# A change to a kernel

A Trainium2 kernel in Tile for eight cores. Each change is traced through the code before it is run; then its result is given, and at the end why.

## The inputs

From the reference program:

~~~python
kernel_name = 'mk_conv_attn_hybrid_d2_conv_nhwc384_r4_77bb5d'
~~~

The reference program's inputs, by name, type and shape, before any split over the cores:

~~~text
x: bfloat16 [8, 32, 32, 96]
L0_conv_Wg: bfloat16 [96, 8]
L0_conv_bg: bfloat16 [8]
L0_conv_W1: bfloat16 [8, 96, 384]
L0_conv_b1: bfloat16 [8, 384]
L0_conv_W2: bfloat16 [8, 384, 96]
L0_conv_b2: bfloat16 [8, 96]
L1_attn_w_attn: bfloat16 [288, 96]
L1_attn_b_attn: bfloat16 [288]
L1_attn_w_proj: bfloat16 [96, 96]
L1_attn_b_proj: bfloat16 [96]
L1_ffn_gate_w: bfloat16 [96, 4]
L1_ffn_gate_b: bfloat16 [4]
L1_ffn_w1: bfloat16 [4, 96, 384]
L1_ffn_b1: bfloat16 [4, 384]
L1_ffn_w2: bfloat16 [4, 384, 96]
L1_ffn_b2: bfloat16 [4, 96]
~~~

## The kernel

This version passes the check below.

~~~python
from contextlib import ExitStack
from concourse import bass, mybir
from concourse.masks import make_identity
from concourse.libnrt import PhysicalAddress, get_dma_mask_from_physical, logical_to_physical_core_id
BF = mybir.dt.bfloat16
F32 = mybir.dt.float32
ACTF = mybir.ActivationFunctionType
ALU = mybir.AluOpType
AX = mybir.AxisListType.X
ENG = mybir.EngineType
def input_shard_spec():
    return {"x": (("core_a", "core_b", "hbm"), None, None, None)}
def kernel(tc, ins, outs):
    nc = tc.nc
    out = outs[0]
    P = 128
    D = 96
    HID = 384
    C = 8
    NE0 = 8
    NE1 = 4
    H = 6
    ins = {k: v[tuple(slice(None) for _ in v.shape)] for k, v in ins.items()}
    out = out[tuple(slice(None) for _ in out.shape)]
    with (
        tc.tile_pool(name="w", bufs=1) as wp,
        tc.tile_pool(name="work", bufs=2) as work,
        tc.tile_pool(name="hbuf", bufs=6) as hp,
        tc.tile_pool(name="pbig", bufs=2, space=bass.MemoryType.PSUM) as pbig,
        tc.tile_pool(name="py", bufs=3, space=bass.MemoryType.PSUM) as py,
        tc.tile_pool(name="psm", bufs=1, space=bass.MemoryType.PSUM) as psm,
        tc.manual_schedule(engines={ENG.Activation, ENG.DVE}),
    ):
        def sm(shape, dt=F32, name="sm"):
            return psm.tile(shape, dt, tag="sm", name=name)
        def yb(shape, dt=F32, name="yb"):
            return py.tile(shape, dt, tag="yb", name=name)
        def mm(o, lhsT, rhs, start=True, stop=True, **kw):
            return nc.tensor.matmul(o, lhsT, rhs, start=start, stop=stop, **kw)
        def blockmask(nblk, per, name):
            t = wp.tile([nblk * per, nblk, D], BF, name=name)
            nc.gpsimd.memset(t[:].rearrange("p a b -> p (a b)").bitcast(F32), 1.0019378662109375)
            nc.gpsimd.affine_select(
                out=t[:], in_=t[:], compare_op=ALU.is_ge, fill=0.0, base=0,
                pattern=[[-per, nblk], [0, D]], channel_multiplier=1,
            )
            nc.gpsimd.affine_select(
                out=t[:], in_=t[:], compare_op=ALU.is_ge, fill=0.0, base=per - 1,
                pattern=[[per, nblk], [0, D]], channel_multiplier=-1,
            )
            return t
        def ones_rows(t, eng):
            eng.memset(t[D : t.shape[0], :].bitcast(F32), 1.0019378662109375)
        x_tok = wp.tile([P, C, D], BF, name="x_tok")
        xf = ins["x"].rearrange("b h w d -> (b h w) d")
        for i, eng in enumerate((nc.sync, nc.scalar)):
            eng.dma_start(
                out=x_tok[:, 4 * i : 4 * i + 4, :].rearrange("p (a c) d -> p a c d", a=2),
                in_=xf[512 * i : 512 * i + 512].rearrange("(a p c) d -> p a c d", a=2, c=2),
            )
        w1 = wp.tile([P, NE0, HID], BF, name="w1")
        w1v = ins["L0_conv_W1"].rearrange("e d f -> d e f")
        ones = wp.tile([P, 1], BF, name="ones")
        nc.vector.memset(ones[:], 1.0)
        tbl = wp.tile([P, 1], BF, name="tbl")
        mhalf = wp.tile([P, 8], F32, name="mhalf")
        nc.vector.memset(mhalf[:], -0.5)
        g3 = wp.tile([D, 32, 3], F32, name="g3")
        nc.vector.memset(g3[:], 1.0 / 3072.0)
        nc.vector.memset(w1[D:P].rearrange("p e f -> p (e f)").bitcast(F32), 0.0)
        nc.scalar.dma_start(out=w1[D : D + 1, :, :], in_=ins["L0_conv_b1"].unsqueeze(0))
        wg0 = wp.tile([D + 1, NE0], BF, name="wg0")
        nc.scalar.dma_start(out=wg0[0:D, :], in_=ins["L0_conv_Wg"][:, :])
        nc.sync.dma_start(out=w1[0:D, 0:2, :], in_=w1v[:, 0:2, :])
        nc.scalar.dma_start(out=wg0[D : D + 1, :], in_=ins["L0_conv_bg"].unsqueeze(0))
        nc.scalar.activation(tbl[:], ones[:], ACTF.Gelu)
        w2 = wp.tile([P, NE0, 3, D], BF, name="w2")
        w2v = ins["L0_conv_W2"].rearrange("e (p g) o -> p e g o", g=3)
        nc.scalar.dma_start(out=w2[:, 0:4], in_=w2v[:, 0:4])
        nc.sync.dma_start(out=w1[0:D, 2:8, :], in_=w1v[:, 2:8, :])
        nc.sync.dma_start(out=w2[:, 4:8], in_=w2v[:, 4:8])
        wat = wp.tile([D, 4, D], BF, name="wat")
        nc.sync.dma_start(out=wat[:, 0:3, :], in_=ins["L1_attn_w_attn"].rearrange("(s r) d -> r s d", s=3))
        nc.sync.dma_start(out=wat[:, 3, :], in_=ins["L1_attn_w_proj"][:, :])
        b2r = wp.tile([C * NE0, D], BF, name="b2r")
        nc.sync.dma_start(
            out=b2r[:], in_=ins["L0_conv_b2"].unsqueeze(0).to_broadcast([C, NE0, D])
        )
        waT = wp.tile([D + 1, 4, D], BF, name="waT")
        nc.sync.dma_start(out=waT[D : D + 1, 0:3, :], in_=ins["L1_attn_b_attn"].rearrange("(o s r) -> o s r", o=1, s=3))
        nc.sync.dma_start(out=waT[D : D + 1, 3, :], in_=ins["L1_attn_b_proj"].unsqueeze(0))
        wg1 = wp.tile([D + 1, NE1], BF, name="wg1")
        nc.sync.dma_start(out=wg1[0:D, :], in_=ins["L1_ffn_gate_w"][:, :])
        nc.sync.dma_start(out=wg1[D : D + 1, :], in_=ins["L1_ffn_gate_b"].unsqueeze(0))
        xnT = wp.tile([P, C * P], BF, name="xnT")
        ones_rows(xnT, nc.vector)
        x2T = wp.tile([P, C * P], BF, name="x2T")
        f1 = wp.tile([P, NE1, HID], BF, name="f1")
        nc.vector.memset(f1[D:P].rearrange("p e f -> p (e f)").bitcast(F32), 0.0)
        nc.sync.dma_start(out=f1[0:D, :, :], in_=ins["L1_ffn_w1"].rearrange("e d f -> d e f"))
        nc.sync.dma_start(out=f1[D : D + 1, :, :], in_=ins["L1_ffn_b1"].unsqueeze(0))
        f2 = wp.tile([P, NE1, 3, D], BF, name="f2")
        nc.sync.dma_start(out=f2[:], in_=ins["L1_ffn_w2"].rearrange("e (p g) o -> p e g o", g=3))
        fb2r = wp.tile([4 * NE1, D], BF, name="fb2r")
        nc.sync.dma_start(
            out=fb2r[:], in_=ins["L1_ffn_b2"].unsqueeze(0).to_broadcast([4, NE1, D])
        )
        ones_rows(x2T, nc.vector)
        ident = wp.tile([P, P], BF, name="ident")
        make_identity(nc, ident[:])
        nc.gpsimd.affine_select(
            out=g3[:], in_=g3[:], compare_op=ALU.is_ge, fill=0.0, base=0,
            pattern=[[-3, 32], [0, 3]], channel_multiplier=1,
        )
        nc.gpsimd.affine_select(
            out=g3[:], in_=g3[:], compare_op=ALU.is_ge, fill=0.0, base=2,
            pattern=[[3, 32], [0, 3]], channel_multiplier=-1,
        )
        b2blk = blockmask(C, NE0, "b2blk")
        fb2blk = blockmask(4, NE1, "fb2blk")
        warm = yb([P, 512], F32, "warm")
        for _ in range(5):
            mm(warm[:], ones[:].to_broadcast([P, P]), ones[:].to_broadcast([P, 512]))
        gram = sm([D, D + 1], F32, "gram")
        for i in range(8):
            xc = x_tok[:, i, :]
            mm(gram[:, 0:D], xc, xc, start=(i == 0), stop=(i == 7), skip_group_check=True)
            mm(gram[:, D : D + 1], xc, ones[:], start=False, stop=(i == 7), skip_group_check=True)
        xT_ps = yb([D, C * P], BF, "xT_ps")
        for i in range(8):
            nc.tensor.transpose(xT_ps[:, i * P : (i + 1) * P], x_tok[:, i, :], ident[:])
        junk = work.tile([D, D], F32, name="junk")
        st = work.tile([D, 3], F32, name="st")
        nc.vector.scalar_tensor_tensor(
            out=junk[:], in0=gram[:, 0:D], scalar=1.0, in1=ident[0:D, 0:D],
            op0=ALU.mult, op1=ALU.mult, accum_out=st[:, 1:2],
        )
        nc.vector.tensor_copy(out=st[:, 0:1], in_=gram[:, D : D + 1])
        nc.vector.tensor_scalar(out=st[:, 2:3], in0=gram[:, D : D + 1], scalar1=-1.0, scalar2=None, op0=ALU.mult)
        ones2 = wp.tile([P, 1], BF, name="ones2")
        nc.vector.tensor_copy(out=ones2[0:D], in_=st[:, 0:1])
        nc.vector.memset(ones2[:], 1.0)
        gst_ps = sm([D, 3], F32, "gst_ps")
        mm(gst_ps[:], g3[:].rearrange("p a b -> p (a b)"), st[:])
        for _ in range(4):
            mm(warm[:], ones2[:].to_broadcast([P, P]), ones2[:].to_broadcast([P, 512]))
        gst = work.tile([D, 3], F32, name="gst")
        nc.vector.tensor_copy(out=gst[:], in_=gst_ps[:])
        gvar = work.tile([D, 2], F32, name="gvar")
        nc.vector.scalar_tensor_tensor(
            out=gvar[:, 0:1], in0=gst[:, 0:1], scalar=gst[:, 2:3], in1=gst[:, 1:2],
            op0=ALU.mult, op1=ALU.add,
        )
        nc.vector.tensor_scalar(
            out=gvar[:, 0:1], in0=gvar[:, 0:1], scalar1=0.0, scalar2=1e-5, op0=ALU.max, op1=ALU.add
        )
        nc.gpsimd.tensor_tensor(out=gvar[:, 1:2], in0=gvar[:, 0:1], in1=mhalf[:D, 0:1], op=ALU.pow)
        for hf in range(2):
            hs = slice(hf * 512, hf * 512 + 512)
            nc.vector.tensor_scalar(
                out=xnT[0:D, hs], in0=xT_ps[:, hs], scalar1=gst[:, 2:3], scalar2=gvar[:, 1:2],
                op0=ALU.add, op1=ALU.mult,
            )
        nc.vector.tensor_tensor(
            out=b2blk[:], in0=b2blk[:], in1=b2r[:].unsqueeze(1).to_broadcast([C * NE0, C, D]), op=ALU.mult
        )
        xlT = wp.tile([D + 1, C * P], BF, name="xlT")
        yT = wp.tile([D + 1, C * P], BF, name="yT")
        va = wp.tile([P, C, H, 17], BF, name="va")
        wqk = wp.tile([D + 1, 2, P], BF, name="wqk")
        cbias = wp.tile([P, P], BF, name="cbias")
        kz = wp.tile([P, H, C * P], BF, name="kz")
        hmask = wp.tile([P, H], F32, name="hmask")
        nc.gpsimd.memset(hmask[:], 1.0)
        nc.gpsimd.affine_select(
            out=hmask[:], in_=hmask[:], compare_op=ALU.is_ge, fill=0.0, base=0, pattern=[[-17, H]], channel_multiplier=1,
        )
        nc.gpsimd.affine_select(
            out=hmask[:], in_=hmask[:], compare_op=ALU.is_ge, fill=0.0, base=16, pattern=[[17, H]], channel_multiplier=-1,
        )
        ones_rows(xlT, nc.gpsimd)
        nc.gpsimd.memset(va[:, :, :, 16:17], 1.0)
        nc.gpsimd.memset(wqk[:], 0.0)
        nc.gpsimd.memset(wqk[D : D + 1, 1, 0 : 17 * H].rearrange("p (h d) -> p h d", d=17)[:, :, 0:1], 1.0)
        nc.gpsimd.memset(cbias[:], 0.0)
        nc.gpsimd.affine_select(
            out=cbias[:], in_=cbias[:], compare_op=ALU.is_ge, fill=-1.0e30, base=0,
            pattern=[[1, P]], channel_multiplier=-1,
        )
        nc.gpsimd.memset(kz[:, 0:3].rearrange("p h t -> p (h t)").bitcast(F32), 0.0)
        nc.gpsimd.memset(kz[:, 3:6].rearrange("p h t -> p (h t)").bitcast(F32), 0.0)
        ones_rows(yT, nc.gpsimd)
        lgpad = {}
        for c0, n in ((0, 4), (4, 2), (6, 2)):
            lgpad[c0] = wp.tile([P, n, 8], F32, name="lgpad%d" % c0)
            nc.gpsimd.memset(lgpad[c0][:], -3.0e38)
        acc = wp.tile([P, C, D], F32, name="acc")
        o_sb = wp.tile([P, C, D], BF, name="o_sb")
        gates = {"f": wp.tile([P, C, NE1], F32, name="gf")}
        def top2(lg, nch, E, name):
            m1 = work.tile([P, nch], F32, name=name + "m1")
            nc.vector.tensor_reduce(out=m1[:], in_=lg[:], axis=AX, op=ALU.max)
            l2 = work.tile([P, nch, E], F32, name=name + "l2")
            nc.vector.tensor_tensor(
                out=l2[:], in0=lg[:], in1=m1[:].unsqueeze(2).to_broadcast([P, nch, E]), op=ALU.is_ge
            )
            nc.vector.scalar_tensor_tensor(
                out=l2[:], in0=l2[:], scalar=-3.0e38, in1=lg[:], op0=ALU.mult, op1=ALU.add
            )
            m2 = work.tile([P, nch], F32, name=name + "m2")
            nc.vector.tensor_reduce(out=m2[:], in_=l2[:], axis=AX, op=ALU.max)
            mask = work.tile([P, nch, E], F32, name=name + "mask")
            nc.vector.tensor_tensor(
                out=mask[:], in0=lg[:], in1=m2[:].unsqueeze(2).to_broadcast([P, nch, E]), op=ALU.is_ge
            )
            return m1, m2, mask
        def conv_gates():
            lp = sm([P, C, NE0], F32, "lp")
            for c in range(C):
                mm(lp[:, c, :], xnT[0 : D + 1, c * P : (c + 1) * P], wg0[:])
            lg = work.tile([P, C, NE0], F32, name="clg")
            nc.vector.tensor_copy(out=lg[:], in_=lp[:])
            m1, m2, mask = top2(lg, C, NE0, "c")
            s = work.tile([P, C], F32, name="cs")
            nc.vector.tensor_tensor(out=s[:], in0=m1[:], in1=m2[:], op=ALU.add)
            d = work.tile([P, C, NE0], F32, name="cd")
            nc.vector.scalar_tensor_tensor(
                out=d[:], in0=s[:].unsqueeze(2).to_broadcast([P, C, NE0]), scalar=-0.5, in1=lg[:],
                op0=ALU.mult, op1=ALU.add,
            )
            yield
            t = work.tile([P, C, NE0], F32, name="ct")
            nc.scalar.activation(t[:], d[:], ACTF.Tanh)
            nc.vector.tensor_scalar(out=t[:], in0=t[:], scalar1=0.5, scalar2=0.5, op0=ALU.mult, op1=ALU.add)
            g = work.tile([P, C, NE0], F32, name="cg")
            nc.vector.tensor_tensor(out=g[:], in0=t[:], in1=mask[:], op=ALU.mult)
            gates["c"] = g
        def conv_bias():
            g = gates["c"]
            gb = work.tile([P, C * NE0], BF, name="cgb")
            nc.vector.tensor_copy(out=gb[:], in_=g[:].rearrange("p c e -> p (c e)"))
            gp = sm([C * NE0, P], BF, "gp")
            nc.tensor.transpose(gp[:], gb[:], ident[:])
            gT = work.tile([C * NE0, P], BF, name="cgT")
            nc.vector.tensor_copy(out=gT[:], in_=gp[:])
            gates["bc"] = bc = wp.tile([P, C, D], F32, name="bc")
            for hf in range(2):
                hs = slice(hf * 4, hf * 4 + 4)
                ap = sm([P, 4, D], F32, "ap")
                mm(ap[:], gT[:], b2blk[:, hs, :])
                yield 1
                nc.vector.tensor_tensor(out=bc[:, hs], in0=ap[:], in1=x_tok[:, hs], op=ALU.add)
        def wprep():
            wtp = sm([D, 4, D], BF, "wtp")
            for s in range(4):
                nc.tensor.transpose(wtp[:, s, :], wat[:, s, :], ident[:D, :D])
            nc.vector.tensor_tensor(
                out=fb2blk[:], in0=fb2blk[:], in1=fb2r[:].unsqueeze(1).to_broadcast([4 * NE1, 4, D]), op=ALU.mult
            )
            nc.vector.tensor_copy(out=waT[0:D], in_=wtp[:])
            wv = waT[:, 0:2, :].rearrange("p s (h d) -> p s h d", d=16)
            wo = wqk[:, :, 0 : 17 * H].rearrange("p s (h d) -> p s h d", d=17)
            nc.vector.tensor_scalar(
                out=wo[:, 0, :, 1:17], in0=wv[:, 0], scalar1=0.25, scalar2=None, op0=ALU.mult
            )
            nc.vector.tensor_copy(out=wo[:, 1, :, 1:17], in_=wv[:, 1])
            yield 1
        SAFE = (72.0 / (97.0 * 0.25)) ** 4
        def guard():
            hd16 = wp.tile([D, H, 16], BF, name="hd16")
            nc.gpsimd.memset(hd16[:], 1.0)
            nc.gpsimd.affine_select(
                out=hd16[:], in_=hd16[:], compare_op=ALU.is_ge, fill=0.0, base=0,
                pattern=[[-16, H], [0, 16]], channel_multiplier=1,
            )
            nc.gpsimd.affine_select(
                out=hd16[:], in_=hd16[:], compare_op=ALU.is_ge, fill=0.0, base=15,
                pattern=[[16, H], [0, 16]], channel_multiplier=-1,
            )
            hsum = wp.tile([D, H], F32, name="hsum")
            nc.gpsimd.tensor_copy(out=hsum[:], in_=hd16[:, :, 0])
            yield 2
            gq = sm([D, 2, D], F32, "gq")
            for i in range(2):
                mm(gq[:, i, :], waT[:, i, :], waT[:, i, :], start=i == 0, skip_group_check=True)
            gm = work.tile([D, 2, D], BF, name="gm")
            nc.vector.tensor_tensor(
                out=gm[:], in0=gq[:],
                in1=hd16[:].rearrange("p h d -> p (h d)").unsqueeze(1).to_broadcast([D, 2, D]), op=ALU.mult,
            )
            yield 1
            gp = sm([D, 2, D], F32, "gqk")
            for i in range(2):
                mm(gp[:, i, :], gm[:, i, :], gm[:, 1 - i, :], start=i == 0, skip_group_check=True)
            ga = work.tile([D, D], F32, name="ga")
            nc.vector.tensor_copy(out=ga[:], in_=gp[:, 0, :])
            gj = work.tile([D, D], F32, name="gj")
            gr = work.tile([D, 1], F32, name="gr")
            nc.vector.scalar_tensor_tensor(
                out=gj[:], in0=gp[:, 1, :], scalar=1.0, in1=ga[:], op0=ALU.mult, op1=ALU.mult, accum_out=gr[:],
            )
            yield 1
            gh = sm([1, H], F32, "gh")
            mm(gh[:], gr[:], hsum[:])
            ok = work.tile([1, H], F32, name="ok")
            nc.vector.tensor_scalar(out=ok[:], in0=gh[:], scalar1=SAFE, scalar2=None, op0=ALU.is_le)
            yield 1
            bad = work.tile([1, 1], F32, name="bad")
            nc.vector.tensor_reduce(out=bad[:], in_=ok[:], axis=AX, op=ALU.add)
            flag = wp.tile([1, 1], mybir.dt.int32, name="flag")
            nc.vector.tensor_scalar(
                out=flag[:], in0=bad[:], scalar1=-1.0, scalar2=float(H), op0=ALU.mult, op1=ALU.add
            )
            gates["flag"] = nc.values_load(flag[0:1, 0:1], engines=(ENG.PE, ENG.DVE), min_val=0, max_val=H)
        def shift(c0, n):
            hs = slice(c0 * P, (c0 + n) * P)
            rows = 17 * H
            with tc.If(gates["flag"] > 0):
                mx = work.tile([P, n, H, 2], F32, tag="mx", bufs=1, name="mx")
                nc.vector.memset(mx[:], -3.0e38)
                for h in range(H):
                    qz = work.tile([rows, n * P], BF, tag="qz", bufs=2, name="qz")
                    nc.vector.tensor_scalar(
                        out=qz[:], in0=qf[0:rows, hs], scalar1=hmask[0:rows, h : h + 1], scalar2=None, op0=ALU.mult
                    )
                    for c in range(n):
                        q = c0 + c
                        for i, j0 in enumerate(range(0, q + 1, 4)):
                            js = min(4, q + 1 - j0)
                            rp = sm([P, 4 * P], F32, "rp")
                            mm(rp[:, 0 : js * P], qz[:, c * P : (c + 1) * P], kf[:, j0 * P : (j0 + js) * P],
                               stop=j0 + js <= q, skip_group_check=True)
                            if j0 + js > q:
                                mm(rp[:, (js - 1) * P : js * P], cbias[:], ident[:], start=False, skip_group_check=True)
                            nc.vector.tensor_reduce(
                                out=mx[:, c, h, i : i + 1], in_=rp[:, 0 : js * P], axis=AX, op=ALU.max
                            )
                mn = work.tile([P, n, P], BF, tag="mn", bufs=1, name="mn")
                nc.vector.memset(mn[:], 0.0)
                mv = mn[:, :, 0:rows].rearrange("p c (h d) -> p c h d", d=17)[:, :, :, 0]
                nc.vector.tensor_tensor(out=mv, in0=mx[:, :, :, 0], in1=mx[:, :, :, 1], op=ALU.max)
                nc.vector.tensor_scalar(out=mv, in0=mv, scalar1=-1.0, scalar2=None, op0=ALU.mult)
                sp = sm([P, n * P], F32, "sp")
                mm(sp[:], ident[:], qf[:, hs], stop=False, skip_group_check=True)
                for c in range(n):
                    mm(sp[:, c * P : (c + 1) * P], mn[:, c, :], ident[:], start=False, skip_group_check=True)
                nc.vector.tensor_copy(out=qf[:, hs], in_=sp[:])
        def layernorm(s0, n, dst, name, gaps):
            stt = work.tile([P, n, 6], F32, name=name + "st")
            mvv = work.tile([P, n, 2], F32, name=name + "mv")
            for c in range(n):
                nc.vector.bn_stats(out=stt[:, c, :], in_=acc[:, s0 + c, :])
                if c == 1 and n > 2:
                    yield 1
            for c in range(n):
                nc.vector.bn_aggr(out=mvv[:, c, :], in_=stt[:, c, :])
            ve = work.tile([P, n], F32, name=name + "ve")
            nc.vector.tensor_scalar(out=ve[:], in0=mvv[:, :, 1], scalar1=1e-5, scalar2=None, op0=ALU.add)
            rs = work.tile([P, n], F32, name=name + "rs")
            nc.gpsimd.tensor_tensor(out=rs[:], in0=ve[:], in1=mhalf[:, 0:n], op=ALU.pow)
            yield gaps[0]
            if len(gaps) > 3:
                for _ in range(gaps[3]):
                    yield "m"
            xn = work.tile([P, n, D], BF, name=name + "xn")
            for c in range(n):
                nc.vector.tensor_scalar(
                    out=xn[:, c, :], in0=acc[:, s0 + c, :], scalar1=mvv[:, c, 0:1], scalar2=rs[:, c : c + 1],
                    op0=ALU.subtract, op1=ALU.mult,
                )
                if c == 1 and n > 2:
                    yield 1
            yield gaps[1]
            tp = sm([D, n, P], BF, name + "tp")
            for c in range(n):
                nc.tensor.transpose(tp[:, c, :], xn[:, c, :], ident[:])
            nc.vector.tensor_copy(out=dst, in_=tp[:])
            yield gaps[2]
        qf = wp.tile([P, C * P], BF, name="qf")
        kf = wp.tile([17 * H, C * P], BF, name="kf")
        def qkv(c0, n, gaps, nk=0, g=2):
            hs = slice(c0 * P, (c0 + n) * P)
            if gaps is not None:
                yield from layernorm(c0, n, xlT[0:D, hs].rearrange("d (p c) -> d c p", c=n), "l1", gaps)
            kp = sm([P, n * P], F32, "kp")
            mm(kp[:], wqk[:, 1, :], xlT[:, hs])
            nc.vector.tensor_copy(out=kf[:, hs], in_=kp[0 : 17 * H, :])
            for h in range(nk):
                nc.vector.tensor_scalar(
                    out=kz[0 : 17 * H, h, hs], in0=kf[:, hs], scalar1=hmask[0 : 17 * H, h : h + 1], scalar2=None,
                    op0=ALU.mult,
                )
            for h in range(nk, H):
                rs = slice(17 * h, 17 * h + 17)
                nc.sync.dma_start(out=kz[rs, h, hs], in_=kf[rs, hs])
            yield g
            qp = sm([P, n * P], F32, "qp")
            mm(qp[:], wqk[:, 0, :], xlT[:, hs])
            nc.vector.tensor_copy(out=qf[:, hs], in_=qp[:])
            yield g
            shift(c0, n)
            yield g
            vp = sm([P, n, D], F32, "vp")
            for c in range(n):
                cc = c0 + c
                mm(vp[:, c, :], xlT[:, cc * P : (cc + 1) * P], waT[:, 2, :])
            nc.vector.tensor_copy(
                out=va[:, c0 : c0 + n, :, 0:16],
                in_=vp[:].rearrange("p c (h d) -> p c h d", h=H),
            )
            yield 1
        def moe_units(s0, n, E, xT, w1t, w2t, gkey, last):
            ts = slice(s0 * P, (s0 + n) * P)
            w = n * P
            per = 1024 // w
            cur = {}
            def make(t):
                items = [divmod(per * t + i, 3) for i in range(per)]
                def produce():
                    hps = pbig.tile([P, 1024], F32, tag="big", name="hps")
                    for i, (e, f) in enumerate(items):
                        wv = w1t[:, e, :].rearrange("p (q g) -> p g q", g=3)
                        mm(hps[:, i * w : i * w + w], wv[:, f, :], xT[:, ts])
                    h = hp.tile([P, 1024], BF, tag="h", name="h")
                    nc.scalar.activation(h[:], hps[:], ACTF.Gelu)
                    cur[t] = h
                def consume():
                    h = cur.pop(t)
                    g = gates[gkey]
                    for i, (e, f) in enumerate(items):
                        if f == 0:
                            cur["y"] = yb([P, n, D], F32, "y")
                        y = cur["y"]
                        for c in range(n):
                            mm(y[:, c, :], h[:, i * w + c * P : i * w + (c + 1) * P], w2t[:, e, f, :],
                               start=(f == 0 and c == 0), stop=(f == 2), skip_group_check=True)
                        if f < 2:
                            continue
                        an = acc[:, s0 : s0 + n]
                        if e < E - (2 if not last else 4 if s0 > 2 else 1):
                            split = e == E - (2 if last else 3)
                            if split:
                                tmp = work.tile([P, n, D], F32, tag="part", bufs=2, name="part")
                                cur["part"] = tmp
                            else:
                                tmp = work.tile([P, n, D], F32, tag="tmp", bufs=6, name="tmp")
                            nc.vector.tensor_tensor(
                                out=tmp[:], in0=y[:],
                                in1=g[:, s0 : s0 + n, e : e + 1].to_broadcast([P, n, D]), op=ALU.mult,
                            )
                            hook()
                            if split:
                                continue
                            if not last and e == 0:
                                cur["src"] = gates["bc"][:, s0 : s0 + n] if s0 else tmp[:]
                                if not s0:
                                    continue
                            nc.gpsimd.tensor_tensor(out=an, in0=tmp[:], in1=cur.pop("src", an), op=ALU.add)
                            if not last and not s0 and e == 4:
                                nc.gpsimd.tensor_tensor(out=an, in0=an, in1=gates["bc"][:, 0:n], op=ALU.add)
                            continue
                        dst = (o_sb if last and e == E - 1 else acc)[:, s0 : s0 + n]
                        src = an
                        if not last or s0 < 4:
                            src = cur["part"][:]
                            if last or e == E - 2:
                                dst = src
                        for c in range(n):
                            nc.vector.scalar_tensor_tensor(
                                out=dst[:, c, :], in0=y[:, c, :], scalar=g[:, s0 + c, e : e + 1],
                                in1=src[:, c, :], op0=ALU.mult, op1=ALU.add,
                            )
                            hook()
                        if last and s0 < 4:
                            nc.vector.tensor_tensor(out=o_sb[:, s0 : s0 + n], in0=src, in1=an, op=ALU.add)
                            hook()
                        if not last and e == E - 2:
                            nc.vector.tensor_tensor(out=src, in0=src, in1=an, op=ALU.add)
                return produce, consume
            return [make(t) for t in range(E * 3 // per)]
        o_tiles = {}
        last_p = [None]
        def att_units(c0, n, order):
            cur = {"first": True}
            units = []
            banks = []
            for js in order:
                for h in range(H):
                    for j in js:
                        q0 = max(c0, j)
                        w = (c0 + n - q0) * P
                        if not banks or banks[-1][0] + w > 512:
                            banks.append([0, []])
                        banks[-1][1].append((j, h, q0, w, banks[-1][0]))
                        banks[-1][0] += w
            def make(bb):
                total = sum(b[0] for b in bb)
                items = [(j, h, q0, w, o + 512 * i) for i, b in enumerate(bb) for (j, h, q0, w, o) in b[1]]
                assert all(b[0] == 512 for b in bb[:-1])
                key = (bb[0][1][0][0], bb[0][1][0][1], c0)
                def produce():
                    s_ps = pbig.tile([P, 1024], F32, tag="big", name="s_ps")
                    for j, h, q0, w, o in items:
                        mm(s_ps[:, o : o + w], kz[:, h, j * P : (j + 1) * P], qf[:, q0 * P : q0 * P + w],
                           start=o % 512 == 0, stop=j < c0, skip_group_check=True)
                    for b in range(0, total, 512):
                        diag = [o for j, h, q0, w, o in items if j >= c0 and b <= o < b + 512]
                        while diag:
                            k = 1
                            d = P
                            if len(diag) > 1:
                                d = diag[1] - diag[0]
                                while k < len(diag) and diag[k] - diag[k - 1] == d:
                                    k += 1
                            if diag[0] + d * k > b + 512:
                                k = 1
                                d = P
                            ov = s_ps[:, diag[0] : diag[0] + d * k].rearrange("p (k d) -> p k d", d=d)[:, :, 0:P]
                            mm(ov, ident[:], cbias[:].unsqueeze(1).to_broadcast([P, k, P]), start=False,
                               skip_group_check=True)
                            diag = diag[k:]
                    p = hp.tile([P, 1024], BF, tag="h", name="p")
                    nc.scalar.activation(p[:, 0:total], s_ps[:, 0:total], ACTF.Exp)
                    cur[key] = p
                    last_p[0] = p
                def consume():
                    p = cur.pop(key)
                    if cur["first"]:
                        o_tiles[c0] = yb([P, n, H, 17], F32, "o_ps")
                    o_ps = o_tiles[c0]
                    for j, h, q0, w, o in items:
                        for c in reversed(range(q0, c0 + n)):
                            mm(o_ps[:, c - c0, h, :], p[:, o + (c - q0) * P : o + (c - q0 + 1) * P], va[:, j, h, :],
                               start=cur["first"], stop=(j == c), skip_group_check=True)
                            cur["first"] = False
                return produce, consume
            for i in range(0, len(banks), 2):
                units.append(make(banks[i : i + 2]))
            return units
        def att_finish(c0, n, gaps):
            ts = slice(c0 * P, (c0 + n) * P)
            sl = slice(c0, c0 + n)
            o_ps = o_tiles[c0]
            rden = work.tile([P, n, H], F32, name="rden")
            nc.vector.reciprocal(out=rden[:], in_=o_ps[:, :, :, 16])
            y = work.tile([P, n, D], BF, name="yn")
            nc.vector.tensor_tensor(
                out=y[:].rearrange("p c (h d) -> p c h d", h=H), in0=o_ps[:, :, :, 0:16],
                in1=rden[:].unsqueeze(3).to_broadcast([P, n, H, 16]), op=ALU.mult,
            )
            yield gaps[0]
            tp = sm([D, n * P], BF, "ytp")
            for c in range(n):
                nc.tensor.transpose(tp[:, c * P : (c + 1) * P], y[:, c, :], ident[:])
            nc.vector.tensor_copy(out=yT[0:D, ts], in_=tp[:])
            yield gaps[1]
            pp = sm([P, n, D], F32, "pp")
            yv = yT[:, ts].rearrange("d (a p c) -> d a c p", a=n // 2, c=2)
            for c in range(n):
                mm(pp[:, c, :], yv[:, c // 2, c % 2, :], waT[:, 3, :])
            nc.vector.tensor_tensor(out=acc[:, sl], in0=acc[:, sl], in1=pp[:], op=ALU.add)
            yield from layernorm(
                c0, n, x2T[0:D, ts].rearrange("d (c p) -> d c p", c=n), "l2", gaps[2]
            )
        def ffn_gates(c0, n, gaps, micro):
            sl = slice(c0, c0 + n)
            lp = sm([P, n, NE1], F32, "flg")
            for c in range(n):
                mm(lp[:, c, :], x2T[0 : D + 1, (c0 + c) * P : (c0 + c + 1) * P], wg1[:])
            lgp = lgpad[c0]
            lg = lgp[:, :, 0:NE1]
            nc.vector.tensor_copy(out=lg, in_=lp[:])
            mx = work.tile([P, n, 8], F32, name="fmx")
            for c in range(n):
                nc.vector.max(out=mx[:, c, :], in_=lgp[:, c, :])
            d = work.tile([P, n, NE1], F32, name="fd")
            nc.vector.tensor_tensor(
                out=d[:], in0=lg, in1=mx[:, :, 0:1].to_broadcast([P, n, NE1]), op=ALU.subtract
            )
            gx = work.tile([P, 2, n, NE1], F32, name="fgx")
            ex = gx[:, 1]
            yield gaps[0]
            t = work.tile([P, n, NE1], F32, name="ft")
            nc.scalar.activation(t[:], d[:], ACTF.Tanh, scale=0.5)
            mask = work.tile([P, n, NE1], F32, name="fmask")
            nc.vector.tensor_tensor(
                out=mask[:], in0=lg, in1=mx[:, :, 1:2].to_broadcast([P, n, NE1]), op=ALU.is_ge
            )
            yield gaps[1] or micro
            den = work.tile([P, n, NE1], F32, name="fden")
            nc.vector.tensor_scalar(out=den[:], in0=t[:], scalar1=-1.0, scalar2=1.0, op0=ALU.mult, op1=ALU.add)
            yield micro
            nc.vector.reciprocal(out=den[:], in_=den[:])
            yield micro
            nc.vector.scalar_tensor_tensor(
                out=ex, in0=t[:], scalar=1.0, in1=den[:], op0=ALU.add, op1=ALU.mult
            )
            yield micro
            g = gx[:, 0]
            nc.vector.tensor_tensor(out=g, in0=ex, in1=mask[:], op=ALU.mult)
            yield micro
            zs = work.tile([P, 2, n], F32, name="fzs")
            nc.vector.tensor_reduce(out=zs[:], in_=gx[:], axis=AX, op=ALU.add)
            yield micro
            sg = work.tile([P, n], F32, name="fs")
            nc.vector.scalar_tensor_tensor(
                out=sg[:], in0=zs[:, 1], scalar=1e-9, in1=zs[:, 0], op0=ALU.mult, op1=ALU.add
            )
            yield micro
            nc.vector.reciprocal(out=sg[:], in_=sg[:])
            yield micro
            sgb = sg[:].unsqueeze(2).to_broadcast([P, n, NE1])
            gb = work.tile([P, n, NE1], BF, name="fgb")
            nc.vector.tensor_tensor(out=gb[:], in0=g, in1=sgb, op=ALU.mult)
            nc.vector.tensor_tensor(out=gates["f"][:, sl], in0=g, in1=sgb, op=ALU.mult)
            yield gaps[2]
            gp = sm([n * NE1, P], BF, "fgp")
            nc.tensor.transpose(gp[:], gb[:].rearrange("p c e -> p (c e)"), ident[:])
            gt = work.tile([n * NE1, P], BF, name="fgT")
            nc.vector.tensor_copy(out=gt[:], in_=gp[:])
            yield gaps[3]
            ap = sm([P, n, D], F32, "fap")
            mm(ap[:], gt[:], fb2blk[0 : n * NE1, 0:n, :])
            yield gaps[4]
            nc.vector.tensor_tensor(out=acc[:, sl], in0=acc[:, sl], in1=ap[:], op=ALU.add)
            yield 1
        units = []
        starts = []
        for u in (
            moe_units(0, 2, NE0, xnT, w1, w2, "c", False),
            moe_units(2, 2, NE0, xnT, w1, w2, "c", False),
            moe_units(4, 2, NE0, xnT, w1, w2, "c", False),
            moe_units(6, 2, NE0, xnT, w1, w2, "c", False),
            att_units(0, 4, [[0], [1, 3], [2]]),
            att_units(4, 2, [[0], [1], [2], [3], [4], [5]]),
            att_units(6, 2, [[0], [1], [2], [3], [4], [5], [6], [7]]),
            moe_units(0, 2, NE1, x2T, f1, f2, "f", True),
            moe_units(2, 2, NE1, x2T, f1, f2, "f", True),
            moe_units(4, 2, NE1, x2T, f1, f2, "f", True),
            moe_units(6, 2, NE1, x2T, f1, f2, "f", True),
        ):
            starts.append(len(units))
            units += u
        n = len(units)
        starts.append(n)
        LOOK = 2
        S = starts
        x4 = xlT[0:D, 0 : 4 * P].rearrange("d (a p c) -> d a c p", a=2, c=2)
        bg = [
            (1, conv_bias(), 5, []),
            (4, wprep(), 12, []),
            (8, guard(), S[3], [1]),
            (S[1] + 1, layernorm(0, 2, x4[:, 0], "l1", [2, 1, 1]), S[3], []),
            (S[2], layernorm(2, 2, x4[:, 1], "l1", [2, 1, 1]), S[4], []),
            (S[2], qkv(0, 4, None, 2, 1), S[4], [3, 4]),
            (S[3] + 1, qkv(4, 2, [3, 2, 2], 0, 1), S[5], []),
            (S[4] + 3, qkv(6, 2, [3, 2, 2]), S[6], []),
            (S[5], att_finish(0, 4, [1, 2, [3, 2, 2]]), S[7], []),
            (S[5], ffn_gates(0, 4, [1, 1, 1, 1, 0], 0), S[7], [8]),
            (S[6], att_finish(4, 2, [1, 1, [1, 1, 1]]), S[9], []),
            (S[7] - 1, att_finish(6, 2, [1, 1, [3, 4, 1, 3]]), S[10], [], True),
            (S[6], ffn_gates(4, 2, [2, 1, 2, 1, 0], 0), S[9] + 1, [10]),
            (S[7], ffn_gates(6, 2, [0, 2, 4, 3, 1], "m"), S[10] + LOOK + 2, [11], True),
        ]
        skips = [0] * len(bg)
        done = set()
        micro = set()
        def step(i):
            r = 0
            while r == 0:
                r = next(bg[i][1], None)
            micro.discard(i)
            if r is None:
                done.add(i)
            elif r == "m":
                micro.add(i)
                skips[i] = 0
            else:
                skips[i] = r - 1
        def hook():
            for i in sorted(micro):
                step(i)
        def steps(t, fine):
            for i, b in enumerate(bg):
                if b[0] <= t and i not in done and all(k in done for k in b[3]) and (not fine or len(b) > 4):
                    if skips[i] > 0:
                        skips[i] -= 1
                    else:
                        step(i)
        for u in range(LOOK):
            units[u][0]()
        cg = conv_gates()
        next(cg)
        ordered = ExitStack()
        for t in range(n):
            if t + LOOK == S[4]:
                ordered.enter_context(tc.manual_schedule(engines={ENG.PE}))
            for i, b in enumerate(bg):
                if b[2] == t + LOOK:
                    for _ in b[1]:
                        pass
                    micro.discard(i)
                    done.add(i)
            if t + LOOK < n:
                units[t + LOOK][0]()
            if t == 0:
                next(cg, None)
            steps(t - 1, True)
            units[t][1]()
            steps(t, False)
            if t + LOOK == S[7] + 1:
                keep = yb([P, 512], F32, "keep")
                pv = last_p[0][:, 0:256].unsqueeze(1).to_broadcast([P, 2, 256])
                for _ in range(2):
                    mm(keep[:], ident[:], pv)
        ordered.close()
        late = nc.dram_tensor("late", [7, C * P, D], BF)
        ov = out.rearrange("r h w d -> r (h w) d")
        groups = [(0, 2), (2, 2), (4, 2), (6, 2)]
        with tc.collective(
            replica_groups=[list(range(8))], shared_outs=[late[:, :, :]], sems=len(groups)
        ) as cc:
            for arm in tc.SwitchCoreId([ENG.Pool, ENG.SP], n=128):
                rank = arm.logical % 8
                base = arm.logical - rank
                phys0 = logical_to_physical_core_id(base, 0)
                if rank:
                    pa = PhysicalAddress.from_phys(phys0)
                    mask = get_dma_mask_from_physical(int(arm) % 128, phys0)
                    for k, (c0, n) in enumerate(groups):
                        dst = late[rank - 1, c0 * P : (c0 + n) * P, :].rearrange("(p c) d -> p c d", c=n)
                        cc.remote_dma(
                            dst, o_sb[:, c0 : c0 + n, :], remote_sem=cc.sems[k],
                            pid=pa.pnc, routing_id=pa.rid, dma_engine_mask=mask,
                        )
                else:
                    cc.wait_entry_barrier(synchronizes=[late[:, :, :]])
                    total = sum(
                        bin(get_dma_mask_from_physical(logical_to_physical_core_id(base + r, 0), phys0)).count("1")
                        for r in range(1, 8)
                    )
                    for k, (c0, n) in enumerate(groups):
                        ts = slice(c0 * P, (c0 + n) * P)
                        nc.sync.dma_start(
                            out=ov[0, ts].rearrange("(p c) d -> p c d", c=n), in_=o_sb[:, c0 : c0 + n, :]
                        )
                        src = late[:, c0 * P : (c0 + n) * P, :]
                        cc.wait_inc(cc.sems[k], total, acquire=[src])
                        nc.sync.dma_start(out=ov[1:8, ts], in_=src)
~~~

## The check

Each version is built for the chip and then run in the instruction-level simulator with its race detector on. The run must end, and the outputs must be finite and agree with the reference within bounds. A version can fail by a data race, a semaphore race, a deadlock, NaN or inf, wrong values, a read of memory that it has not written, or a refusal by the build. The simulator fills memory that was never written with NaN and refuses most reads of bytes that still belong to an earlier tile. Tile gives a tile its slot at its first write; tiles of one tag take their slots in the order in which the code first writes them, while other ready work may be reordered; a deadlock over slots is found when the kernel is built.

## Change 1, to the kernel above

~~~diff
--- before.py
+++ after.py
@@ -654,10 +654,10 @@
             (S[2], layernorm(2, 2, x4[:, 1], "l1", [2, 1, 1]), S[4], []),
             (S[2], qkv(0, 4, None, 2, 1), S[4], [3, 4]),
             (S[3] + 1, qkv(4, 2, [3, 2, 2], 0, 1), S[5], []),
-            (S[4] + 3, qkv(6, 2, [3, 2, 2]), S[6], []),
-            (S[5], att_finish(0, 4, [1, 2, [3, 2, 2]]), S[7], []),
-            (S[5], ffn_gates(0, 4, [1, 1, 1, 1, 0], 0), S[7], [8]),
-            (S[6], att_finish(4, 2, [1, 1, [1, 1, 1]]), S[9], []),
+            (S[4] + 3, qkv(6, 2, [5, 4, 3], 0, 3), S[6], [], True),
+            (S[5] - 1, att_finish(0, 4, [2, 2, [4, 3, 2]]), S[7], [], True),
+            (S[5], ffn_gates(0, 4, [2, 3, 6, 2, 0], 0), S[7], [8], True),
+            (S[6] - 1, att_finish(4, 2, [2, 1, [4, 3, 1]]), S[9], [], True),
             (S[7] - 1, att_finish(6, 2, [1, 1, [3, 4, 1, 3]]), S[10], [], True),
             (S[6], ffn_gates(4, 2, [2, 1, 2, 1, 0], 0), S[9] + 1, [10]),
             (S[7], ffn_gates(6, 2, [0, 2, 4, 3, 1], "m"), S[10] + LOOK + 2, [11], True),
~~~

### Trace

1. One hunk, four entries of `bg`.
 - `qkv(6, 2, ...)`: gaps `[5, 4, 3]`, `g=3`, fine flag; same start `S[4] + 3` and deadline. Touches acc, xlT, kf, kz, qf, va and the `sm` bank.
 - `att_finish(0, 4, ...)`: start `S[5] - 1`, gaps `[2, 2, [4, 3, 2]]`, fine. Touches o_ps, yT, acc, x2T.
 - `ffn_gates(0, 4, ...)`: gaps `[2, 3, 6, 2, 0]`, fine. Touches the f-tags, gates and acc.
 - `att_finish(4, 2, ...)`: start `S[6] - 1`, gaps `[2, 1, [4, 3, 1]]`, fine.
 No shapes, tags or deadlines change.

2. Unit numbers. A conv MoE group has 24/4 = 6 units, so S[1..4] = 6, 12, 18, 24. Attention (0,4): 6 + 6 + 3 = 15 banks, 8 units, S[5] = 32. Attention (4,2): 5·3 + 2 = 17 banks, 9 units, S[6] = 41. Attention (6,2): 21 + 2 = 23 banks, 12 units, S[7] = 53. FFN groups have 3 units each: S[8..11] = 56, 59, 62, 65.

3. Visits. `len(b) > 4` adds a visit in `steps(t - 1, True)` before `units[t][1]()`; the other follows it. Call them ta and tb. A yield of r means the next step comes r visits later.

4. qkv(6): could its slower gaps miss unit 41's `produce`? Start 27b; xn 30a; transposes 32a; kf and the six kz DMAs 33b; qf 35a; shift 36b; va 38a; done 38b. Unit 41 is produced at t = 39, and the drain `b[2] == t + LOOK` there stands before it anyway. acc[6:8] was finished by unit 23. The `l1` tags have 2 buffers; qkv(4) takes its last step by t = 30, so at most two sets live. Closed.

5. att_finish(0): does `S[5] - 1` read o_ps before its last matmul? At t = 31 the fine call passes 30, and 31 <= 30 is false. The first step is 31b, after `units[31][1]()`, the last unit of that group. DVE reads follow those matmuls through Tile's dependencies. Then yT at 32b, acc and first statistics 33b, pow 34a, xn 36a and 36b, x2T 38a, done 39a. Its o_ps is read out in the first step, so the yb slot is freed earlier, not later. Closed.

6. ffn_gates(0): `[8]` enters `done` at 39a, and index 9 follows 8 in the same loop, so lp begins at 39a after x2T is written. Tanh 40a; the gate chain 41b (micro is 0, so `while r == 0` runs through); gp and gt 44b; bias add 45b; done 46a. Unit 53 is produced at t = 51. Gates are first read at t = 53. Closed.

7. att_finish(4): the fine call at t = 40 passes 39, below 40, so the first step is 40b, after unit 40, the last of (4,2). ytp 41b, pp 42a, xn 44a, x2T 45b, done 46a. ffn_gates(4) then starts 46b and runs 48, 49, 51, bias at 52, done 53, ahead of its drain at t = 58. The `l2` tags: the first user ended at 39a, this one runs 42a to 45b, the third begins at 52b. The f tags: ffn(0) ends 46a, ffn(4) begins 46b. Two buffers hold.

8. Does any generator keep the single `sm` slot over a yield while another takes it? In DVE program order that would be a cycle. In layernorm, qkv, att_finish and the gp and lp steps the PSUM tile is copied or added before the yield. `ap` in ffn_gates is held over `yield gaps[4]`, but `gaps[4]` is 0 here, and `step` continues at once. The holder with 1 is ffn(6), whose `[11]` dependency puts it after att_finish(6), with ffn(4) finished at 53. shift at 36b opens its If with no `sm` tile held. Closed.

9. Ordering of acc[0:4]: the pp add, the layernorm reads and the fap add are successive steps of 8 then 9, before unit 53's accumulation. Tile issues the semaphores, and engine pairs on one PSUM bank are serialised; no raw wait changes. ACT still meets its Tanh in code order: the one at 40a stands after unit 42's Exp and needs only earlier DVE work.

10. The riskiest new access is the o_ps read at 31b and 40b; `b[0] <= t` with the fine call passing `t - 1` puts it after the last consume. No fault was found, so the forecast is a pass.

Verdict before the run: it passes the check (chance of passing: 94 in 100).

### Result

The version passed the check.

## Why change 1 passed

A near version deadlocked:

~~~text
concourse.bass_interp.DeadlockException: Deadlock detected!
Tile l2tp_1746 (needed by I-1747, InstMatmult from kernel.py::376) is waiting for a slot of tag 'sm' of pool 'psm' (bufs=1); all of that tag's slots are held by fap_1744.
If the tiles on a line above must be live at the same time, raise bufs= for their tag or give some of them another tag.
Core 0, ins I-1748, InstMatmult from kernel.py::376 deadlocked waiting for instruction I-1747, InstMatmult from kernel.py::376 to start in instruction I-1748
Core 0, ins I-1749, InstTensorCopy from kernel.py::377 deadlocked waiting for instruction I-1747, InstMatmult from kernel.py::376 to complete in instruction I-1749
[cut]
~~~

From that version to this one:

~~~diff
--- before.py
+++ after.py
@@ -657,5 +657,5 @@
             (S[4] + 3, qkv(6, 2, [5, 4, 3], 0, 3), S[6], [], True),
             (S[5] - 1, att_finish(0, 4, [2, 2, [4, 3, 2]]), S[7], [], True),
-            (S[5], ffn_gates(0, 4, [2, 3, 6, 2, 2], 0), S[7], [8], True),
+            (S[5], ffn_gates(0, 4, [2, 3, 6, 2, 0], 0), S[7], [8], True),
             (S[6] - 1, att_finish(4, 2, [2, 1, [4, 3, 1]]), S[9], [], True),
             (S[7] - 1, att_finish(6, 2, [1, 1, [3, 4, 1, 3]]), S[10], [], True),
~~~

The tightest place is the single slot of tag `sm`: `psm` has `bufs=1`. `ffn_gates` fills `ap` (named `fap`), executes `yield gaps[4]`, and only then emits the DVE add that reads it. In this version `gaps[4]` is 0 for `ffn_gates(0, 4, ...)`, and `while r == 0` in `step` runs on, so the matmul and the add leave together at visit 45b (t = 45, second call of `steps`). `att_finish(4, 2, ...)`, the next entry, emits its `l2tp` transposes and copy at that same visit, after the add.

The near version has 2 there, which moves the add to 46b. At 45b the `l2tp` transposes and their DVE copy are then emitted first. The message names this pair: `l2tp_1746` waits for the slot held by `fap_1744`, and the copy I-1749 waits on transpose I-1747. The lines that close the cycle are cut. Likely they are DVE order: `manual_schedule` holds DVE to code order, so the add that frees `fap` stands behind that copy.

The deciding rule, from code and message: with one slot, a tile's last reader must be emitted before the next tile's consumer when both are on the same ordered engine. Tile finds the near version's cycle while building.

On a chip. No chip run of this version is shown, and a pass in the simulator leaves that open.

The trace in hindsight. The forecast was right. Step 8 decided it, asking which `sm` tile stays held over a yield and answering with `gaps[4]` and `while r == 0`. The unit numbers and the visits 44b, 45b and 46a recount correctly.

Step 7 is false in "the third begins at 52b": 52b is the `rden` step of `att_finish(6, 2, ...)`; its `l2` tiles are first written at 53b.

Step 8 is incomplete at "The holder with 1 is ffn(6)", which is true of `ffn_gates` alone: `conv_bias` also holds `ap` over `yield 1`, but it is drained at the top of t = 3, before `wprep` may start at 4.

Step 10 ranks the `o_ps` read riskiest; the near run shows the `fap` slot was the tight place. The pass settles the slot doubts for this schedule.

To carry over. When yield counts of interleaved generators change under a fixed engine order, list each tile of a one-slot tag still unread at a yield, and check which other generator claims that tag before the reader is emitted.
